# ScalarE layernorm statistics split into stages that write into the normalised-row buffer, with the ScalarE step reordered, the last step folded into the common path, and an extra edge-landing wait on VectorE

A Trainium2 kernel in raw Bass, reviewed for correctness before it was run.

## The reference

~~~python
import numpy as np
import jax
import jax.numpy as jnp
def _softmax(x, axis=-1):
    return jax.nn.softmax(x, axis=axis)
def _gelu(x):
    return jax.nn.gelu(x, approximate=True)
def _silu(x):
    return jax.nn.silu(x)
def _sigmoid(x):
    return jax.nn.sigmoid(x)
def _layernorm(x, axis=-1, eps=1e-05):
    m = jnp.mean(x, axis=axis, keepdims=True)
    v = jnp.var(x, axis=axis, keepdims=True)
    return (x - m) / jnp.sqrt(v + eps)
def _scatter_add(tgt, idx, src, axis=0):
    return tgt.at[idx].add(src)
def _segment_sum(src, seg, n):
    return jax.ops.segment_sum(src, seg, n)
kernel_name = 'mk_gnn_preln_d1_gnn_r8_a14c38'
def setup_inputs(seed: int=0):
    np.random.seed(seed)
    _w = jnp.asarray
    def _rec_inputs():
        import jax
        import jax.numpy as jnp
        _gk = jax.random.key(seed)
        x = -0.000202 + 1 * jax.random.normal(jax.random.fold_in(_gk, 1), (6250, 128), jnp.float32)
        _s = jax.random.randint(jax.random.fold_in(_gk, 2), (50000,), 0, 6250, jnp.int32)
        _d = jax.random.randint(jax.random.fold_in(_gk, 3), (50000,), 0, 6250, jnp.int32)
        _loop = jnp.arange(6250, dtype=jnp.int32)
        src = jnp.concatenate([_s, _d, _loop])
        dst = jnp.concatenate([_d, _s, _loop])
        _o = jnp.argsort(dst, stable=True)
        src = src[_o]
        dst = dst[_o]
        edge_attr_128 = -8.16379e-05 + 0.999858 * jax.random.normal(jax.random.fold_in(_gk, 12), (106250, 128), jnp.float32)
        return (x, src, dst, edge_attr_128)
    x, src, dst, edge_attr_128 = _rec_inputs()
    def _L0_gnn_setup():
        import jax, jax.numpy as jnp
        import numpy as np
        N_NODES = 6250
        N_EDGES = 100000
        F_X = 128
        F_E = 128
        HIDDEN = 512
        F_OUT = 128
        key = jax.random.key(seed)
        k1, k2, k3, k4, k5, k6 = jax.random.split(key, 6)
        nodes = jax.random.normal(k1, (N_NODES, F_X), dtype=jnp.float32)
        edge_attr = jax.random.normal(k2, (N_EDGES, F_E), dtype=jnp.float32)
        senders = jax.random.randint(k3, (N_EDGES,), 0, N_NODES, dtype=jnp.int32)
        receivers = jax.random.randint(k4, (N_EDGES,), 0, N_NODES, dtype=jnp.int32)
        W1 = jax.random.normal(k5, (F_E + F_X, HIDDEN), dtype=jnp.float32) * (1.0 / np.sqrt(F_E + F_X))
        b1 = jnp.zeros((HIDDEN,), dtype=jnp.float32)
        W2 = jax.random.normal(k6, (HIDDEN, F_OUT), dtype=jnp.float32) * (1.0 / np.sqrt(HIDDEN))
        b2 = jnp.zeros((F_OUT,), dtype=jnp.float32)
        return {'nodes': nodes, 'edge_attr': edge_attr, 'senders': senders, 'receivers': receivers, 'W1': W1, 'b1': b1, 'W2': W2, 'b2': b2}
    _L0_gnn_all = _L0_gnn_setup()
    _L0_gnn_in = {k: v for k, v in _L0_gnn_all.items() if k in ('W1', 'b1', 'W2', 'b2')}
    del _L0_gnn_all
    return {'x': x, 'src': src, 'dst': dst, 'edge_attr_128': edge_attr_128, 'L0_gnn_W1': _L0_gnn_in['W1'], 'L0_gnn_b1': _L0_gnn_in['b1'], 'L0_gnn_W2': _L0_gnn_in['W2'], 'L0_gnn_b2': _L0_gnn_in['b2']}
def reference(x, src, dst, edge_attr_128, L0_gnn_W1, L0_gnn_b1, L0_gnn_W2, L0_gnn_b2):
    import jax
    import jax.numpy as jnp
    def _L0_gnn_ref(nodes, edge_attr, senders, receivers, W1, b1, W2, b2):
        import jax, jax.numpy as jnp
        import numpy as np
        N_NODES = 6250
        N_EDGES = 100000
        F_X = 128
        F_E = 128
        HIDDEN = 512
        F_OUT = 128
        agg = jax.ops.segment_sum(edge_attr, receivers, num_segments=N_NODES)
        x = jnp.concatenate([agg, nodes], axis=1)
        h = jax.nn.relu(x @ W1 + b1)
        return h @ W2 + b2
    h = jnp.maximum(_layernorm(x, axis=-1), 0.0)
    x = x + _L0_gnn_ref(h, edge_attr_128, src, dst, L0_gnn_W1, L0_gnn_b1, L0_gnn_W2, L0_gnn_b2)
    return x
_drawn_inputs = setup_inputs
def setup_inputs(seed=0):
    import zlib
    import numpy as np
    out = dict(_drawn_inputs(seed))
    spreads = {'L0_gnn_b1': (0.0, 0.1), 'L0_gnn_b2': (0.0, 0.1)}
    factors = {}
    for name, (base, spread) in spreads.items():
        noise = np.random.default_rng([zlib.crc32(name.encode()), seed]).standard_normal(out[name].shape)
        drawn = base * np.exp(spread * noise) if base else spread * noise
        out[name] = jnp.asarray(drawn.astype(out[name].dtype))
    for name, factor in factors.items():
        out[name] = (out[name] * factor).astype(out[name].dtype)
    return out
~~~

## The kernel before

This version failed with a data race:

~~~text
RaceCondition: Single-core race (core 0)
WRITE(scratch) without proper synchronization with prior op WRITE(scratch) which is Activation instruction #9, but this WRITE is only synchronized with Activation instructions through #0.
Prior Instruction I-593 : ACT Activation wait:S[x_first_landed]>=16 out=[dt.float32@scratch_set:[[128, 128], [1, 128]], dt.float32@negmean_set:[[4, 128], [1, 1]]] in=[dt.float32@xs_set:[[6400, 128], [1, 128]], 0, -0.0078125, 0] func=ActivationFunctionType.Copy 
Current Instruction I-594 : ACT Activation out=[dt.float32@scratch_set:[[128, 128], [1, 128]], dt.float32@negmean_set+1:[[4, 128], [1, 1]]] in=[dt.float32@xs_set+128:[[6400, 128], [1, 128]], 0, -0.0078125, 0] func=ActivationFunctionType.Copy  update:S[means_ready]++1
~~~

Parts that the change does not touch are left out, as marked.

~~~python
from contextlib import ExitStack
import concourse.bass as bass
from concourse import mybir
P = 128
F32 = mybir.dt.float32
F32R = mybir.dt.float32r
BF16 = mybir.dt.bfloat16
I32 = mybir.dt.int32
ALU = mybir.AluOpType
ACT = mybir.ActivationFunctionType
AX_X = mybir.AxisListType.X
G = 5
CHUNK = P * G
W = 48
SC = 7
BLOCK = 2 * P
LEAD = 6
WIDE = 512
PARTS = [(0, 2), (2, 2), (4, 3)]
BANK = [0, 1, 2, 3, 0, 1, 2, 3, 0, 1, 2, 0, 1, 2]
PLAIN = [0, 3]
HALVED = [1, 2, 4, 5, 6]
POOLED = 6
SINCE = [next(d for d in range(1, 15) if BANK[(i - d) % 14] == BANK[i]) for i in range(14)]
def graph_layer(nc, x, dst, edge_attr, W1, b1, W2, b2, out):
    N, F = x.shape
    E = edge_attr.shape[0]
    H = W1.shape[1]
    HT = H // P
    FULL = E // CHUNK
    REST = E - FULL * CHUNK
    KREST = REST // G
    NCH = FULL + 1
    NB = -(-N // BLOCK)
    NLAST = N - (NB - 1) * BLOCK
    STEPS = NB - 1
    CA, CB = P, NCH - P
    NWIDE = -(-N // WIDE)
    assert F == P and H == HT * P and HT == 4
    assert REST == KREST * G and 0 < KREST <= P and CHUNK % REST == 0
    assert STEPS % 2 == 0 and (STEPS - 1) * SC < NCH <= STEPS * SC and NLAST % 2 == 0
    HALF_AGG = NWIDE // 2 * WIDE
    LASTC = NCH - (STEPS - 1) * SC
    assert LASTC == 6
    def width(b):
        return NLAST // 2 if isinstance(b, int) and b == NB - 1 else P
    with ExitStack() as ctx:
        def sb(name, shape, dt=F32):
            return ctx.enter_context(nc.sbuf_tensor(name, shape, dt))
        def sem(name):
            return ctx.enter_context(nc.semaphore(name))
        edges = sb("edges", [P, 2 * SC, G * F])
        aggT = sb("aggT", [P, NWIDE * WIDE])
        hT_hi = sb("hT_hi", [P, NB * BLOCK], F32R)
        hT_lo = sb("hT_lo", [P, NB * BLOCK], F32R)
        xs = sb("xs", [P, NB, 2 * F])
        relA = sb("relA", [P, CHUNK])
        relB = sb("relB", [CB, CHUNK])
        relT = sb("relT", [P, STEPS * SC, G])
        relT_h = sb("relT_h", [P, STEPS * SC, G], BF16)
        colA = sb("colA", [P, 6])
        colB = sb("colB", [CB, 6])
        limit = sb("limit", [P, 2])
        limit_i = sb("limit_i", [P, 2], I32)
        base_tab = sb("base_tab", [1, STEPS, 8], I32)
        over = sb("over", [1, 1])
        flag = sb("flag", [1, 1], I32)
        onehot = sb("onehot", [P, len(PLAIN), G, W])
        onehot_h = sb("onehot_h", [P, len(HALVED), W, G], BF16)
        rem = sb("rem", [P, len(HALVED), G * F])
        low = sb("low", [P, len(HALVED), G * F], BF16)
        iota = sb("iota", [P, WIDE])
        iota_h = sb("iota_h", [P, W, G], BF16)
        ident = sb("ident", [P, P])
        w1 = sb("w1", [P, 2, H])
        w1_hi = sb("w1_hi", [P, 2, H], F32R)
        w1_lo = sb("w1_lo", [P, 2, H], F32R)
        agg_hi = sb("agg_hi", [P, 2, BLOCK], F32R)
        agg_lo = sb("agg_lo", [P, 2, BLOCK], F32R)
        w2 = sb("w2", [P, HT, F])
        b1_row = sb("b1_row", [HT, P])
        b1_col = sb("b1_col", [P, HT])
        b2_all = sb("b2_all", [P, F])
        scratch = sb("scratch", [P, F])
        negmean = sb("negmean", [P, 2, 2])
        squares = sb("squares", [P, 2, 2])
        var = sb("var", [P, 2])
        vareps = sb("vareps", [P, 2])
        rstd = sb("rstd", [P, 2, 2])
        shift = sb("shift", [P, 2, 2])
        coef = sb("coef", [P, 3, 2])
        xn = sb("xn", [P, 2, 2, F])
        hidden = [sb(f"hidden{i}", [P, HT, BLOCK]) for i in range(2)]
        outrow = sb("outrow", [P, 2, 2 * F])
        early = [h[:, :, :].rearrange("p t n -> p (t n)").bitcast(I32) for h in hidden]
        dstA = early[0][:, 0:CHUNK]
        dstB = early[1][0:CB, 0:CHUNK]
        iota_wi = early[0][:, CHUNK:CHUNK + W * G].rearrange("p (w g) -> p w g", g=G)
        iota_i = xn[:, :, :, :].rearrange("p a b n -> p (a b n)").bitcast(I32)
        wide_hot = edges[:, 2:6, :].rearrange("p a b -> p (a b)").rearrange("p (g w) -> p g w", g=G)
        wide_dst = sb("wide_dst", [P, G])
        bank = [ctx.enter_context(nc.psum_tensor(f"bank{i}", [P, 512], F32)) for i in range(8)]
        chunk_ps = bank[0:4]
        hid_ps = bank[4:6]
        tr_ps = bank[6]
        out_ps = bank[7]
        bases_ps = bank[3]
        dst_landed = [sem(f"dst_landed{i}") for i in range(2)]
        x_first_landed = sem("x_first_landed")
        x_landed = [sem(f"x_landed{i}") for i in range(2)]
        x_last_landed = sem("x_last_landed")
        weights_landed = sem("weights_landed")
        edges_landed = [sem(f"edges_landed{i}") for i in range(2 * len(PARTS))]
        constants_ready = sem("constants_ready")
        iota_i_ready = sem("iota_i_ready")
        iota_ready = sem("iota_ready")
        agg_cleared = sem("agg_cleared")
        rel_ready = sem("rel_ready")
# ... lines 119 to 126 left out
        agg_added = sem("agg_added")
        means_ready = sem("means_ready")
        squares_ready = sem("squares_ready")
        var_step = sem("var_step")
        rstd_ready = sem("rstd_ready")
        xn_ready = sem("xn_ready")
        residual_ready = sem("residual_ready")
# ... lines 134 to 140 left out
        agg_lo_ready = sem("agg_lo_ready")
        h_turned = sem("h_turned")
        hT_hi_ready = sem("hT_hi_ready")
        hT_lo_ready = sem("hT_lo_ready")
# ... lines 145 to 164 left out
        def at(t, i, n=1):
            return t[:, bass.ds(i, n)]
        def landed(eng, s, par, q, k):
            for i, (k0, n) in enumerate(PARTS):
                if k == k0:
                    eng.wait_ge(edges_landed[par * len(PARTS) + i], 16 * (q + 1))
            if isinstance(s, int) and s == STEPS - 1 and k == LASTC - 1:
                eng.wait_ge(edges_landed[par * len(PARTS) + 2], 16 * (q + 2))
        def is_last(s):
            return isinstance(s, int) and s == STEPS - 1
        def plain(s, k):
            return k in PLAIN
        def upper(t):
            n = t.shape[-1]
            return t.bitcast(BF16)[:, 1:2 * n:2]
        def take_apart(ops, eng, k, slot, n, rem_sem, low_sem):
            i = HALVED.index(k)
# ... lines 182 to 187 left out
        def _(sp):
# ... lines 189 to 194 left out
            def load(s, par, i, refill=True):
# ... lines 196 to 198 left out
                sp.dma_start(edges[:, par * SC + k0:par * SC + k0 + n, :],
                             chunks_v[:, bass.ds(s * SC + k0, n), :]
                             ).then_inc(edges_landed[par * len(PARTS) + i], 16)
            def load_x(b, par, q):
                if not isinstance(q, int) or q > 0:
                    sp.wait_ge(x_landed[par], 16 * q)
                sp.dma_start(xs[:, bass.ds(b, 1), :], x_v[:, bass.ds(b, 1), :]).then_inc(x_landed[par], 16)
            def store(n, par, b=None):
                b = n if b is None else b
                sp.wait_ge(out_added, n + 1)
                w = width(b)
                if w == P:
                    sp.dma_start(out_v[:, bass.ds(b, 1), :], outrow[:, par:par + 1, :]).then_inc(stored[par], 16)
                else:
                    sp.dma_start(out_last_v, outrow[0:w, par, :]).then_inc(stored[par], 16)
# ... lines 214 to 220 left out
            with sp.Fori(0, 9) as m:
                for par in range(2):
# ... lines 223 to 227 left out
                    load(s, par, 2)
            s = STEPS - 2
            for i in range(len(PARTS)):
                load(s, 0, i)
            load_x(s + 1, 1, 10)
            store(s - 4, 0)
            s = STEPS - 1
            load(s, 1, 0)
            load(s, 1, 1)
# ... lines 237 to 246 left out
            with sp.If(again > 0):
                with sp.Fori(0, FULL) as c:
                    sp.wait_ge(wide_summed, c * NWIDE + 1)
                    sp.dma_start(edges[:, 0:1, :], chunks_v[:, bass.ds(c, 1), :]).then_inc(wide_landed, 16)
                sp.wait_ge(wide_summed, FULL * NWIDE + 1)
                sp.dma_start(edges[0:KREST, 0, :], rest_v).then_inc(wide_landed, 16)
# ... lines 253 to 259 left out
        def _(pool):
# ... lines 261 to 271 left out
            def layernorm(b, par):
                w = width(b)
                pool.wait_ge(squares_ready, b + 1)
                nc.gpsimd.tensor_tensor(var[0:w, :], squares[0:w, par, :], coef[0:w, 0, :], ALU.mult).then_inc(var_step, 1)
                pool.wait_ge(var_step, 3 * b + 1)
                nc.gpsimd.tensor_tensor(vareps[0:w, :], var[0:w, :], coef[0:w, 1, :], ALU.add).then_inc(var_step, 1)
                pool.wait_ge(var_step, 3 * b + 2)
                nc.gpsimd.tensor_tensor(rstd[0:w, par, :], vareps[0:w, :], coef[0:w, 2, :], ALU.pow).then_inc(var_step, 1)
                pool.wait_ge(var_step, 3 * b + 3)
                nc.gpsimd.tensor_tensor(shift[0:w, par, :], negmean[0:w, par, :], rstd[0:w, par, :],
                                        ALU.mult).then_inc(rstd_ready, 1)
            def add_b2(b):
                w = width(b)
                pool.wait_ge(xn_ready, b + 1)
                r = xs[0:w, bass.ds(b, 1), :].rearrange("p b (j f) -> p (b j) f", j=2)
                nc.gpsimd.tensor_tensor(r, r, b2_all[0:w, :].unsqueeze(1).to_broadcast([w, 2, F]),
                                        ALU.add).then_inc(residual_ready, 1)
            def finish(n, par, b, again=False):
                w = width(b)
                pool.wait_ge(out_copied, n + 1)
                pool.wait_ge(residual_ready, NB if again else b + 1)
                row = outrow[0:w, par, :]
                nc.gpsimd.tensor_tensor(row, row, xs[0:w, bass.ds(b, 1), :].rearrange("p b f -> p (b f)"),
                                        ALU.add).then_inc(out_added, 1)
            def step(s, par, q):
                landed(pool, s, par, q, 4)
                if not isinstance(s, int) or s > 0:
                    pool.wait_ge(chunk_summed, s * SC)
                take_apart(nc.gpsimd, pool, POOLED, par * SC + POOLED, s, pool_rem_ready, pool_low_ready)
                layernorm(s + 1, 1 - par)
                add_b2(s + 1)
                if not isinstance(s, int) or s >= 2:
                    finish(s - 2, par, s - 2)
            layernorm(0, 0)
            nc.gpsimd.memset(aggT[:, HALF_AGG:], 0.0).then_inc(agg_cleared, 1)
            pool.wait_ge(weights_landed, 16 * 4)
            add_b2(0)
            step(0, 0, 0)
            pool.wait_ge(w1_hi_ready, 1)
            nc.gpsimd.tensor_tensor(w1_lo[:, :, :], w1[:, :, :], w1_hi[:, :, :].bitcast(F32), ALU.subtract).then_inc(w1_ready, 1)
            step(1, 1, 0)
            step(2, 0, 1)
            step(3, 1, 1)
            with pool.Fori(2, (STEPS - 2) // 2) as m:
                step(2 * m, 0, m)
                step(2 * m + 1, 1, m)
            step(STEPS - 2, 0, (STEPS - 2) // 2)
            layernorm(NB - 1, 0)
            add_b2(NB - 1)
            for b in range(NB - 4, NB):
                finish(b, b % 2, b)
            pool.wait_ge(flag_ready, 1)
            again = pool.value_load(flag[0:1, 0:1], min_val=0, max_val=1)
            with pool.If(again > 0):
                with pool.Fori(0, (NB - 1) // 2) as i:
                    finish(NB + 2 * i, 1, 2 * i, again=True)
                    finish(NB + 2 * i + 1, 0, 2 * i + 1, again=True)
                finish(2 * NB - 1, 1, NB - 1, again=True)
        @block.scalar
        def _(act):
            act.dma_start(xs[:, 0:3, :], x_v[:, 0:3, :]).then_inc(x_first_landed, 16)
            act.dma_start(b1_row[:, :], b1.rearrange("(t p) -> t p", p=P)).then_inc(weights_landed, 16)
            act.dma_start(b2_all[:, :], b2.partition_broadcast(P)).then_inc(weights_landed, 16)
            act.dma_start(w1[:, :, :], W1.rearrange("(t p) h -> p t h", p=P)).then_inc(weights_landed, 16)
            act.dma_start(w2[:, :, :], W2.rearrange("(t p) f -> p t f", p=P)).then_inc(weights_landed, 16)
            act.dma_start(xs[0:NLAST // 2, NB - 1, :], x_last_v).then_inc(x_last_landed, 16)
            act.wait_ge(iota_i_ready, 2)
            nc.scalar.activation(iota_h[:, :, :], iota_wi[:, :, :], ACT.Copy).then_inc(iota_ready, 1)
            nc.scalar.activation(iota[:, :], iota_i[:, :], ACT.Copy).then_inc(iota_ready, 1)
            def statistics(b, par):
                w = width(b)
                row = lambda j: xs[0:w, bass.ds(b, 1), j * F:(j + 1) * F].rearrange("p b f -> p (b f)")
                for j in range(2):
                    ins = nc.scalar.activation(scratch[0:w, :], row(j), ACT.Copy, scale=-1.0 / F,
                                               accum_out=negmean[0:w, par, j:j + 1])
                ins.then_inc(means_ready, 1)
                act.wait_ge(means_ready, b + 1)
                for j in range(2):
                    ins = nc.scalar.activation(scratch[0:w, :], row(j), ACT.Square, bias=negmean[0:w, par, j:j + 1],
                                               accum_out=squares[0:w, par, j:j + 1])
                ins.then_inc(squares_ready, 1)
            def normalise(b, par):
                w = width(b)
                act.wait_ge(rstd_ready, b + 1)
                if not isinstance(b, int) or b >= 2:
                    act.wait_ge(h_turned, b - 1)
                for j in range(2):
                    ins = nc.scalar.activation(
                        xn[0:w, par, j, :], xs[0:w, bass.ds(b, 1), j * F:(j + 1) * F].rearrange("p b f -> p (b f)"),
                        ACT.Relu, bias=shift[0:w, par, j:j + 1], scale=rstd[0:w, par, j:j + 1])
                ins.then_inc(xn_ready, 1)
            def h_out(b):
                w = width(b)
                act.wait_ge(h_turned, b + 1)
                nc.scalar.activation(hT_hi[:, bass.ds(b * BLOCK, 2 * w)], tr_ps[:, 0:2 * w],
                                     ACT.Copy).then_inc(hT_hi_ready, 1)
            def copy_out(n, par, b, q):
                w = width(b)
                act.wait_ge(out_summed, n + 1)
                if not isinstance(q, int) or q > 0:
                    act.wait_ge(stored[par], 16 * q)
                nc.scalar.activation(outrow[0:w, par, :], out_ps[0:w, 0:2 * F], ACT.Copy).then_inc(out_copied, 1)
            def round_agg(n, par, b, added):
                w = width(b)
                act.wait_ge(agg_added, added)
                if not isinstance(n, int) or n >= 2:
                    act.wait_ge(hidden_summed, 2 * n - 2)
                nc.scalar.activation(agg_hi[:, par, 0:2 * w].rearrange("f (j p) -> f j p", j=2),
                                     aggT[:, bass.ds(b * BLOCK, 2 * w)].rearrange("f (p j) -> f j p", j=2),
                                     ACT.Copy).then_inc(agg_hi_ready, 1)
            def relu(n, par, b, first=False):
                w = width(b)
                for t in range(HT):
                    if t % 2 == 0:
                        act.wait_ge(hidden_summed, 2 * n + t // 2 + 1)
                    if t == 0 and not first:
                        act.wait_ge(out_summed, n - 1)
                    nc.scalar.activation(hidden[par][:, t, 0:2 * w],
                                         hid_ps[t // 2][:, (t % 2) * 2 * w:(t % 2 + 1) * 2 * w], ACT.Relu,
                                         bias=b1_col[:, t:t + 1]).then_inc(hidden_ready, 1)
            def load_x_landed(b, q):
                if b is NB - 1 and isinstance(b, int):
                    act.wait_ge(x_last_landed, 16)
                elif not isinstance(b, int) or b >= 3:
                    act.wait_ge(x_landed[q[1]], 16 * q[0])
            def step(s, par, q):
                h_out(s)
                load_x_landed(s + 1, (q, 1 - par))
                statistics(s + 1, 1 - par)
                if not isinstance(s, int) or s > 0:
                    round_agg(s - 1, 1 - par, s - 1, s * SC + 2)
                if not isinstance(s, int) or s >= 2:
                    copy_out(s - 2, par, s - 2, q - 1)
                normalise(s + 1, 1 - par)
                if not isinstance(s, int) or s > 0:
                    relu(s - 1, 1 - par, s - 1, first=isinstance(s, int) and s < 3)
            act.wait_ge(x_first_landed, 16)
            statistics(0, 0)
            normalise(0, 0)
            act.wait_ge(weights_landed, 64)
            nc.scalar.activation(w1_hi[:, :, :], w1[:, :, :], ACT.Copy).then_inc(w1_hi_ready, 1)
            step(0, 0, 0)
            act.wait_ge(columns_turned, 2)
            nc.scalar.activation(b1_col[:, :], hid_ps[0][:, 0:HT], ACT.Copy).then_inc(hidden_ready, HT)
            act.wait_ge(hidden_ready, HT)
            for s in (1, 2):
                step(s, s % 2, s // 2)
            with act.Fori(1, (STEPS - 2) // 2) as m:
                step(2 * m + 1, 1, m)
                step(2 * m + 2, 0, m + 1)
            s = STEPS - 1
            h_out(s)
            act.wait_ge(x_last_landed, 16)
            statistics(NB - 1, 0)
            round_agg(s - 1, 0, s - 1, s * SC + 2)
            copy_out(s - 2, 1, s - 2, (s - 2) // 2)
            normalise(NB - 1, 0)
            for b in (NB - 2, NB - 1):
                round_agg(b, b % 2, b, NCH)
                if b == NB - 2:
                    relu(NB - 3, 0, NB - 3)
                    h_out(NB - 1)
                    copy_out(NB - 3, 0, NB - 3, (NB - 3) // 2)
            for b in (NB - 2, NB - 1):
                relu(b, b % 2, b)
            for b in (NB - 2, NB - 1):
                copy_out(b, b % 2, b, b // 2)
            act.wait_ge(flag_ready, 1)
            again = act.value_load(flag[0:1, 0:1], min_val=0, max_val=1)
            with act.If(again > 0):
                act.wait_ge(wide_added, NCH * NWIDE + 1)
                def again_block(n, par, b, q):
                    round_agg(n, par, b, NCH)
                    relu(n, par, b)
                    copy_out(n, par, b, q)
                with act.Fori(0, (NB - 1) // 2) as i:
                    again_block(NB + 2 * i, 1, 2 * i, i + NB // 2)
                    again_block(NB + 2 * i + 1, 0, 2 * i + 1, i + NB // 2 + 1)
                again_block(2 * NB - 1, 1, NB - 1, NB - 1)
        @block.vector
        def _(dve):
            links = [0]
            def link(ins):
                links[0] += 1
                ins.then_inc(vec_step, 1)
                dve.wait_ge(vec_step, links[0])
            def build(c, s, k):
                if not plain(s, k):
                    nc.vector.tensor_tensor(
                        onehot_h[:, HALVED.index(k), :, :], at(relT_h, c).to_broadcast([P, W, G]), iota_h[:, :, :],
                        ALU.is_equal).then_inc(onehot_ready, 1)
                    return
                hot = onehot[:, PLAIN.index(k), :, :]
                nc.vector.tensor_tensor(
                    hot, at(relT, c).rearrange("p c g -> p (c g)").unsqueeze(2).to_broadcast([P, G, W]),
                    iota[:, 0:W].unsqueeze(1).to_broadcast([P, G, W]), ALU.is_equal).then_inc(onehot_ready, 1)
            def rest_of_h(b):
                w = width(b)
                dve.wait_ge(hT_hi_ready, b + 1)
                cols = bass.ds(b * BLOCK, 2 * w)
                nc.vector.tensor_tensor(hT_lo[:, cols], tr_ps[:, 0:2 * w], hT_hi[:, cols].bitcast(F32),
                                        ALU.subtract).then_inc(hT_lo_ready, 1)
            def rest_of_agg(n, par, b):
                w = width(b)
                dve.wait_ge(agg_hi_ready, n + 1)
                split = lambda t: t.rearrange("f (j p) -> f j p", j=2)
                nc.vector.tensor_tensor(split(agg_lo[:, par, 0:2 * w]),
                                        aggT[:, bass.ds(b * BLOCK, 2 * w)].rearrange("f (p j) -> f j p", j=2),
                                        split(agg_hi[:, par, 0:2 * w].bitcast(F32)), ALU.subtract).then_inc(agg_lo_ready, 1)
            def parts(s, par, q, k):
                if plain(s, k) or k == POOLED:
                    return
                landed(dve, s, par, q, [k0 for k0, _ in PARTS if k0 <= k][-1])
                take_apart(nc.vector, dve, k, par * SC + k, s * (len(HALVED) - 1) + HALVED.index(k), rem_ready, low_ready)
            def add_chunk(c, base, slot, first=False):
                dve.wait_ge(chunk_summed, c + 1)
                if not first:
                    dve.wait_ge(agg_added, c)
                win = aggT[:, bass.ds(base, W)]
                nc.vector.tensor_tensor(win, chunk_ps[BANK[slot]][:, 0:W], win, ALU.add).then_inc(agg_added, 1)
            def step(s, par, q):
                last = is_last(s)
                _, bases = nc.values_load_multi_w_load_instructions(
                    base_tab[0:1, bass.ds(s, 1), :].rearrange("a s k -> a (s k)"), engines=[dve.engine], min_val=0,
                    max_val=N - 1, skip_runtime_bounds_check_because="clamped when written")
                for k in range(LASTC if last else SC):
                    c = s * SC + k
                    if k + LEAD < SC and (not last or k + LEAD < LASTC):
                        build(c + LEAD, s, k + LEAD)
                        parts(s, par, q, k + LEAD)
                    elif not last and not (is_last(s + 1) and k + LEAD - SC >= LASTC):
                        build(c + LEAD, s + 1, k + LEAD - SC)
                        parts(s + 1, 1 - par, q + par, k + LEAD - SC)
                    add_chunk(c, bases[k], par * SC + k, first=isinstance(c, int) and c == 0)
                    if k == 2:
                        rest_of_h(s)
                    if k == 3 and (not isinstance(s, int) or s >= 1):
                        rest_of_agg(s - 1, 1 - par, s - 1)
            def turned(half, done=None):
                if half == 0:
                    nc.vector.tensor_copy(relT[:, 0:P, 0:4].rearrange("p c g -> p g c"),
                                          hid_ps[0][:, :].rearrange("p (g c) -> p g c", c=P))
                    ins = nc.vector.tensor_copy(relT[:, 0:P, 4], hid_ps[1][:, 0:P])
                else:
                    ins = nc.vector.tensor_copy(relT[:, P:NCH, :].rearrange("p c g -> p g c"),
                                                out_ps[:, 0:G * CB].rearrange("p (g c) -> p g c", c=CB))
                ins.then_inc(done, 1)
            nc.vector.memset(base_tab[:, :, :], 0)
            nc.vector.memset(aggT[:, 0:HALF_AGG], 0.0).then_inc(agg_cleared, 1)
# ... lines 521 to 527 left out
            dve.wait_ge(rel_copied, 1)
            dve.wait_ge(iota_ready, 2)
            build(0, 0, 0)
            link(nc.vector.tensor_copy(relT_h[:, 0:P, :], relT[:, 0:P, :]))
# ... lines 532 to 534 left out
            dve.wait_ge(columns_turned, 1)
            nc.vector.tensor_scalar(base_tab[:, 0:STEPS - 1, 0:SC],
                                    bases_ps[0:1, 0:(STEPS - 1) * SC].rearrange("a (s k) -> a s k", k=SC), 0.0,
                                    float(N - 1), ALU.max, ALU.min)
            nc.vector.tensor_scalar(base_tab[:, STEPS - 1, 0:LASTC], bases_ps[0:1, (STEPS - 1) * SC:NCH], 0.0,
                                    float(N - 1), ALU.max, ALU.min).then_inc(bases_ready, 1)
            dve.wait_ge(bases_ready, 1)
            dve.wait_ge(agg_cleared, 2)
            step(0, 0, 0)
            dve.wait_ge(rel_turned, 2)
            turned(1, rel_copied)
            dve.wait_ge(rel_copied, 2)
            nc.vector.tensor_copy(relT_h[:, P:NCH, :], relT[:, P:NCH, :])
            dve.wait_ge(constants_ready, 2)
            for (d, col, rel), lim in zip(halves, (limit[:, 0:1], limit[0:CB, 1:2])):
# ... lines 550 to 552 left out
                nc.vector.tensor_tensor(col[:, 4:5], col[:, 2:3], col[:, 3:4], ALU.max).then_inc(overrun_ready, 1)
            step(1, 1, 0)
            dve.wait_ge(columns_turned, 2)
            link(nc.vector.tensor_reduce(over[:, :], out_ps[0:1, 0:NCH], AX_X, ALU.max))
            nc.vector.tensor_scalar(flag[:, :], over[:, :], 0.0, None, ALU.is_gt).then_inc(flag_ready, 1)
            for s in range(2, 5):
                step(s, s % 2, s // 2)
            with dve.Fori(2, (STEPS - 4) // 2) as m:
                step(2 * m + 1, 1, m)
                step(2 * m + 2, 0, m + 1)
            for s in range(STEPS - 3, STEPS):
                step(s, s % 2, s // 2)
            rest_of_agg(NB - 2, (NB - 2) % 2, NB - 2)
            rest_of_h(NB - 1)
# ... lines 567 to 569 left out
            with dve.If(again > 0):
                for col, rel, d in ((colA, relA, dstA), (colB, relB, dstB)):
                    hot = edges[0:rel.shape[0], 1, 0:CHUNK]
                    nc.vector.tensor_scalar(hot, rel[:, :], float(W), None, ALU.is_ge).then_inc(wide_dst_ready, 1)
                    nc.vector.tensor_scalar(col[:, 5:6], col[:, 0:1], 1.0, None, ALU.add).then_inc(wide_dst_ready, 1)
                    dve.wait_ge(wide_dst_ready, 2 if rel is relA else 4)
                    nc.vector.scalar_tensor_tensor(rel[:, :], rel[:, :], col[:, 5:6], hot, ALU.add,
                                                   ALU.mult).then_inc(wide_rel_ready, 1)
                    dve.wait_ge(wide_rel_ready, 1 if rel is relA else 2)
                dve.wait_ge(wide_summed, 1)
                turned(0, rel_copied)
                turned(1, wide_added)
                def wide(c):
                    with dve.Fori(0, NWIDE) as j:
                        n = c * NWIDE + j
                        dve.wait_ge(wide_added, n + 1)
                        nc.vector.tensor_scalar(wide_dst[:, :], at(relT, c).rearrange("p c g -> p (c g)"),
                                                wide_base[:, bass.ds(j, 1)], None, ALU.subtract).then_inc(wide_dst_ready, 1)
                        dve.wait_ge(wide_dst_ready, 4 + n + 1)
                        nc.vector.tensor_tensor(wide_hot[:, :, :], wide_dst[:, :].unsqueeze(2).to_broadcast([P, G, WIDE]),
                                                iota[:, :].unsqueeze(1).to_broadcast([P, G, WIDE]),
                                                ALU.is_equal).then_inc(wide_hot_ready, 1)
                        dve.wait_ge(wide_summed, n + 2)
                        win = aggT[:, bass.ds(j * WIDE, WIDE)]
                        nc.vector.tensor_tensor(win, chunk_ps[0][:, :], win, ALU.add).then_inc(wide_added, 1)
                wide_base = xn[:, 0, 0, 0:NWIDE]
                for j in range(NWIDE):
                    nc.vector.memset(wide_base[:, j:j + 1], float(j * WIDE + 1)).then_inc(wide_rel_ready, 1)
                dve.wait_ge(wide_rel_ready, 2 + NWIDE)
                with dve.Fori(0, NCH) as c:
                    wide(c)
                with dve.Fori(0, (NB - 1) // 2) as i:
# ... lines 602 to 605 left out
        def _(pe):
            def turn_rel(half, done):
                for g in range(G):
                    if half == 0:
                        o = hid_ps[0][:, g * P:(g + 1) * P] if g < 4 else hid_ps[1][:, 0:P]
                        ins = nc.tensor.transpose(o, relA[:, g:CHUNK:G], ident[:, :])
                    else:
                        ins = nc.tensor.transpose(out_ps[:, g * CB:(g + 1) * CB], relB[:, g:CHUNK:G],
                                                  ident[0:CB, 0:CB])
                ins.then_inc(done, 1)
            def turn_columns(o, i):
                nc.tensor.transpose(o[0:1, 0:P], colA[:, i:i + 1], ident[:, :])
                return nc.tensor.transpose(o[0:1, P:NCH], colB[:, i:i + 1], ident[0:CB, 0:CB])
            def sum_chunk(c, s, par, q, k):
                kp = KREST if isinstance(c, int) and c == NCH - 1 else P
                slot = par * SC + k
                landed(pe, s, par, q, k)
                pe.wait_ge(onehot_ready, c + 1)
                if isinstance(c, int) and c == 3:
                    pe.wait_ge(bases_ready, 1)
                if not isinstance(c, int) or c >= SINCE[slot]:
                    pe.wait_ge(agg_added, c - SINCE[slot] + 1)
                sums_ps = chunk_ps[BANK[slot]][:, 0:W]
                if plain(s, k):
                    for g in range(G):
                        ins = nc.tensor.matmul(sums_ps, edges[0:kp, slot, g * F:(g + 1) * F],
                                               onehot[0:kp, PLAIN.index(k), g, :], start=(g == 0), stop=(g == G - 1))
                else:
# ... lines 634 to 639 left out
                    for g in range(G):
                        hot, cols = onehot_h[0:kp, i, :, g], slice(g * F, (g + 1) * F)
                        nc.tensor.matmul(sums_ps, high[0:kp, cols], hot, start=(g == 0), stop=False)
                        nc.tensor.matmul(sums_ps, middle[0:kp, cols], hot, start=False, stop=False)
                        ins = nc.tensor.matmul(sums_ps, low[0:kp, i, cols], hot, start=False, stop=(g == G - 1))
                ins.then_inc(chunk_summed, 1)
            def turn_x(b, par, first=False):
                w = width(b)
                pe.wait_ge(xn_ready, b + 1)
                if not first:
                    pe.wait_ge(hT_lo_ready, b)
                for j in range(2):
                    ins = nc.tensor.transpose(tr_ps[:, j * w:(j + 1) * w], xn[0:w, par, j, :], ident[0:w, 0:w])
                ins.then_inc(h_turned, 1)
            def layer1(n, par, b):
                w = width(b)
                pe.wait_ge(agg_lo_ready, n + 1)
                for t in range(HT):
# ... lines 658 to 660 left out
                    cols = slice(t * P, (t + 1) * P)
                    here = bass.ds(b * BLOCK, 2 * w)
                    products = ((w1_hi, 1, hT_hi[:, here]), (w1_hi, 1, hT_lo[:, here]), (w1_lo, 1, hT_hi[:, here]),
                                (w1_hi, 0, agg_hi[:, par, 0:2 * w]), (w1_hi, 0, agg_lo[:, par, 0:2 * w]),
# ... lines 665 to 667 left out
                    if t % 2 == 1:
                        ins.then_inc(hidden_summed, 1)
            def layer2(n, par, b):
                w = width(b)
                if not isinstance(n, int) or n > 0:
                    pe.wait_ge(out_copied, n)
                for j in range(2):
                    for t in range(HT):
                        if j == 0:
                            pe.wait_ge(hidden_ready, (n + 1) * HT + t + 1)
                        ins = nc.tensor.matmul(out_ps[0:w, j * F:(j + 1) * F], hidden[par][:, t, j * w:(j + 1) * w],
                                               w2[:, t, :], start=(t == 0), stop=(t == HT - 1))
                ins.then_inc(out_summed, 1)
            def step(s, par, q):
                for k in range(LASTC if is_last(s) else SC):
                    sum_chunk(s * SC + k, s, par, q, k)
# ... lines 684 to 719 left out
            with pe.If(again > 0):
# ... lines 721 to 724 left out
                def wide(c, kp):
                    with pe.Fori(0, NWIDE) as j:
# ... lines 727 to 729 left out
                        for g in range(G):
                            ins = nc.tensor.matmul(chunk_ps[0][:, :], edges[0:kp, 0, g * F:(g + 1) * F],
                                                   wide_hot[0:kp, g, :], start=(g == 0), stop=(g == G - 1))
                        ins.then_inc(wide_summed, 1)
                with pe.Fori(0, FULL) as c:
                    wide(c, P)
# ... lines 736 to 743 left out
_INS = ["x", "dst", "edge_attr_128", "L0_gnn_W1", "L0_gnn_b1", "L0_gnn_W2", "L0_gnn_b2"]
def kernel(**inputs):
# ... lines 746 to 751 left out
    for name in _INS:
        a = _np.ascontiguousarray(inputs[name])
        arrays[f"in_{name}"] = a
        args.append(nc.dram_tensor(f"in_{name}", a.shape, _mybir.dt.from_np(a.dtype), kind="ExternalInput").ap())
    out = nc.dram_tensor("out_rows", inputs["x"].shape, F32, kind="ExternalOutput").ap()
# ... lines 757 to 760 left out
~~~

## The change

The two statistics passes per block need an elementwise output that nobody reads. Instead of one shared scratch tile they now use the slots of `xn` that `normalise` fills afterwards, so the two rows of a block never share an output. The stages become `means`, `sum_squares` and `normalise`, with the semaphore waits moved into `step` and other ScalarE work placed between the stages. The final step uses the same `step` function, and VectorE also waits for the short last edge chunk before splitting it.

~~~diff
--- before.py
+++ after.py
@@ -80,9 +80,8 @@
         w2 = sb("w2", [P, HT, F])
         b1_row = sb("b1_row", [HT, P])
         b1_col = sb("b1_col", [P, HT])
         b2_all = sb("b2_all", [P, F])
-        scratch = sb("scratch", [P, F])
         negmean = sb("negmean", [P, 2, 2])
         squares = sb("squares", [P, 2, 2])
         var = sb("var", [P, 2])
         vareps = sb("vareps", [P, 2])
@@ -337,25 +336,24 @@
             act.dma_start(xs[0:NLAST // 2, NB - 1, :], x_last_v).then_inc(x_last_landed, 16)
             act.wait_ge(iota_i_ready, 2)
             nc.scalar.activation(iota_h[:, :, :], iota_wi[:, :, :], ACT.Copy).then_inc(iota_ready, 1)
             nc.scalar.activation(iota[:, :], iota_i[:, :], ACT.Copy).then_inc(iota_ready, 1)
-            def statistics(b, par):
-                w = width(b)
-                row = lambda j: xs[0:w, bass.ds(b, 1), j * F:(j + 1) * F].rearrange("p b f -> p (b f)")
+            def row_of_x(b, j):
+                return xs[0:width(b), bass.ds(b, 1), j * F:(j + 1) * F].rearrange("p b f -> p (b f)")
+            def means(b, par):
+                w = width(b)
                 for j in range(2):
-                    ins = nc.scalar.activation(scratch[0:w, :], row(j), ACT.Copy, scale=-1.0 / F,
+                    ins = nc.scalar.activation(xn[0:w, par, j, :], row_of_x(b, j), ACT.Copy, scale=-1.0 / F,
                                                accum_out=negmean[0:w, par, j:j + 1])
                 ins.then_inc(means_ready, 1)
-                act.wait_ge(means_ready, b + 1)
+            def sum_squares(b, par):
+                w = width(b)
                 for j in range(2):
-                    ins = nc.scalar.activation(scratch[0:w, :], row(j), ACT.Square, bias=negmean[0:w, par, j:j + 1],
-                                               accum_out=squares[0:w, par, j:j + 1])
+                    ins = nc.scalar.activation(xn[0:w, par, j, :], row_of_x(b, j), ACT.Square,
+                                               bias=negmean[0:w, par, j:j + 1], accum_out=squares[0:w, par, j:j + 1])
                 ins.then_inc(squares_ready, 1)
             def normalise(b, par):
                 w = width(b)
-                act.wait_ge(rstd_ready, b + 1)
-                if not isinstance(b, int) or b >= 2:
-                    act.wait_ge(h_turned, b - 1)
                 for j in range(2):
                     ins = nc.scalar.activation(
                         xn[0:w, par, j, :], xs[0:w, bass.ds(b, 1), j * F:(j + 1) * F].rearrange("p b f -> p (b f)"),
                         ACT.Relu, bias=shift[0:w, par, j:j + 1], scale=rstd[0:w, par, j:j + 1])
@@ -388,26 +386,33 @@
                         act.wait_ge(out_summed, n - 1)
                     nc.scalar.activation(hidden[par][:, t, 0:2 * w],
                                          hid_ps[t // 2][:, (t % 2) * 2 * w:(t % 2 + 1) * 2 * w], ACT.Relu,
                                          bias=b1_col[:, t:t + 1]).then_inc(hidden_ready, 1)
-            def load_x_landed(b, q):
-                if b is NB - 1 and isinstance(b, int):
+            def step(s, par, q):
+                if is_last(s):
                     act.wait_ge(x_last_landed, 16)
-                elif not isinstance(b, int) or b >= 3:
-                    act.wait_ge(x_landed[q[1]], 16 * q[0])
-            def step(s, par, q):
+                elif not isinstance(s, int) or s >= 2:
+                    act.wait_ge(x_landed[1 - par], 16 * q)
                 h_out(s)
-                load_x_landed(s + 1, (q, 1 - par))
-                statistics(s + 1, 1 - par)
+                means(s + 1, 1 - par)
+                act.wait_ge(means_ready, s + 2)
                 if not isinstance(s, int) or s > 0:
                     round_agg(s - 1, 1 - par, s - 1, s * SC + 2)
+                sum_squares(s + 1, 1 - par)
+                act.wait_ge(rstd_ready, s + 2)
                 if not isinstance(s, int) or s >= 2:
                     copy_out(s - 2, par, s - 2, q - 1)
                 normalise(s + 1, 1 - par)
+                if is_last(s):
+                    round_agg(s, par, s, NCH)
                 if not isinstance(s, int) or s > 0:
                     relu(s - 1, 1 - par, s - 1, first=isinstance(s, int) and s < 3)
+            act.wait_ge(iota_ready, 2)
             act.wait_ge(x_first_landed, 16)
-            statistics(0, 0)
+            means(0, 0)
+            act.wait_ge(means_ready, 1)
+            sum_squares(0, 0)
+            act.wait_ge(rstd_ready, 1)
             normalise(0, 0)
             act.wait_ge(weights_landed, 64)
             nc.scalar.activation(w1_hi[:, :, :], w1[:, :, :], ACT.Copy).then_inc(w1_hi_ready, 1)
             step(0, 0, 0)
@@ -418,21 +423,12 @@
                 step(s, s % 2, s // 2)
             with act.Fori(1, (STEPS - 2) // 2) as m:
                 step(2 * m + 1, 1, m)
                 step(2 * m + 2, 0, m + 1)
-            s = STEPS - 1
-            h_out(s)
-            act.wait_ge(x_last_landed, 16)
-            statistics(NB - 1, 0)
-            round_agg(s - 1, 0, s - 1, s * SC + 2)
-            copy_out(s - 2, 1, s - 2, (s - 2) // 2)
-            normalise(NB - 1, 0)
-            for b in (NB - 2, NB - 1):
-                round_agg(b, b % 2, b, NCH)
-                if b == NB - 2:
-                    relu(NB - 3, 0, NB - 3)
-                    h_out(NB - 1)
-                    copy_out(NB - 3, 0, NB - 3, (NB - 3) // 2)
+            step(STEPS - 1, 1, (STEPS - 1) // 2)
+            h_out(NB - 1)
+            copy_out(NB - 3, 0, NB - 3, (NB - 3) // 2)
+            round_agg(NB - 1, 0, NB - 1, NCH)
             for b in (NB - 2, NB - 1):
                 relu(b, b % 2, b)
             for b in (NB - 2, NB - 1):
                 copy_out(b, b % 2, b, b // 2)
@@ -481,8 +477,9 @@
             def parts(s, par, q, k):
                 if plain(s, k) or k == POOLED:
                     return
                 landed(dve, s, par, q, [k0 for k0, _ in PARTS if k0 <= k][-1])
+                landed(dve, s, par, q, k)
                 take_apart(nc.vector, dve, k, par * SC + k, s * (len(HALVED) - 1) + HALVED.index(k), rem_ready, low_ready)
             def add_chunk(c, base, slot, first=False):
                 dve.wait_ge(chunk_summed, c + 1)
                 if not first:
~~~

## The check

The check is the build for the chip, then a run in the instruction-level simulator with its race detector on. The run must end, and the outputs must be finite and agree with the reference within bounds. The ways it can end:

A. it passes
B. a data race: two accesses to the same memory (SBUF, PSUM or DRAM) that nothing orders, a PSUM bank conflict among them
C. a semaphore race: a wait that different increments can meet, or an increment or clear that is not ordered with a wait and can change what the wait sees
D. deadlock or hang: instructions wait on each other for ever, whether the build finds the cycle, the simulator stops, or the run times out
E. NaN or inf turns up in an output or on the way
F. wrong values: finite, but they differ from the reference by more than the check allows
G. a read of memory that was never written or still holds another tile's data, or an access out of bounds
H. the build refuses the kernel: no space, an operand or instruction that the hardware rules do not allow, or a check of the builder such as low-precision accumulation
I. the chip stops the program with an error

## The review, before the run

**The reported race.** The two Copy activations of one block both wrote `scratch[0:w, :]` with no wait between them. They now write `xn[0:w, par, j, :]`, disjoint in `j`, and their accumulator outputs are disjoint columns of `negmean`.

`sum_squares` rewrites the same slots after `act.wait_ge(means_ready, s + 2)`. Block b = s+1 is the (s+2)th increment, and it sits on the second activation, so both are covered. `normalise` rewrites them after `act.wait_ge(rstd_ready, s + 2)`. GpSimd raises that only after `squares_ready >= b + 1`, so the wait reaches back through both Square activations. Block 0 has the same waits with value 1.

**`xn` against TensorE.** `normalise` lost its `h_turned` wait, but the first write is now earlier, in `means(s + 1, 1 - par)`. Before it, `h_out(s)` waits `h_turned >= s + 1`. The last reader of that half is `turn_x(s - 1)`, which needs only s. Safe.

**`xn` against `iota_i`.** `iota_i` is a bitcast of all of `xn`, and `means(0, 0)` now writes it before any GpSimd round trip. The new `act.wait_ge(iota_ready, 2)` covers the ScalarE copy that reads it. `iota_i_ready >= 2` covers the GpSimd writes. No visible code reads `iota_i` elsewhere. The fallback's `wide_base` comes after `rest_of_h(NB-1)`.

**Small statistics tiles.** `negmean[par]` and `squares[par]` of block b-2 were consumed before `rstd_ready >= b-1`, which ScalarE has already waited for. `rstd` and `shift` are rewritten after `squares_ready >= b+1`, an increment that follows `normalise(b-2)` on ScalarE. The `var` and `vareps` chain uses `var_step` 3b+1 to 3b+3.

**x landing counts.** Block 3 is s=2, q=1: `x_landed[1] >= 16`. Block 23 is s=22, q=11: 176, the eleventh odd load. Block 22 needs 160, the tenth even load. Block 24 uses `x_last_landed`. These equal the old values. The wait now precedes `h_out(s)`. The visible SP work for step s depends on chunks of s-2 and on `store(s-4)`, not on `h_out(s)`.

**Deadlock from the reorder.**
- `sum_squares(s+1)` now follows `round_agg(s-1)`, which needs `agg_added >= 7s+2`. VectorE reaches that at k=1 of its step s, before `rest_of_h(s)` at k=2, and without GpSimd's `layernorm(s+1)`.
- `copy_out(s-2)` now follows the `rstd_ready` wait. GpSimd reaches `layernorm(s+1)` before its own `finish(s-2)`, so no cycle appears.

**Last step.** With STEPS=24 and NB=25, `step(23, 1, 11)` gives `round_agg(22, 0, 22, 163)`, `copy_out(21, 1, 21, 10)`, `normalise(24, 0)`, `round_agg(23, 1, 23, 167)` and `relu(22, 0, 22)`. Then come `h_out(24)`, `copy_out(22, ...)` and `round_agg(24, ...)`. The old tail had these in the same order, with `hidden_summed` at 44 and 46.

**VectorE wait.** In step 22, k=6, `parts(23, 1, 11, 5)` waits `edges_landed[5] >= 192`, then 208. Odd steps give 12 loads of 16, and the short chunk makes 13. TensorE already waits for the same 208. The load should need slot 12 freed by step 21, not chunk 160, which VectorE has not yet added. Stale rows above KREST=2 in that slot are initialised and excluded by `kp`.

**Numerics.** Sum of -x/128, then the sum of (x-mean)², scaled, plus eps, to the power -0.5: correct. Per the Trainium skill's "ScalarE: Activation LUTs", bias and scale are applied before the function, as `normalise` needs. The last block uses w=53 in every stage.

**Shapes and names.** `is_last` is in scope and false for loop values. No visible use of `scratch`, `statistics` or `load_x_landed` remains.

**Least trusted place.** The earlier run stopped at its tenth ScalarE instruction, so everything later went unchecked. The weak points are outside the visible text:
- how SP orders the two last loads that share `edges_landed[5]`;
- what orders the `coef` fills before GpSimd reads them;
- the early reuse of `out_ps` between the `over` reduction and `layer2(0)`.

A. 64%, B. 16%, C. 4%, D. 6%, E. 1%, F. 5%, G. 2%, H. 1%, I. 1%

Forecast: A.

## The result

The version passed the check.

## Why

**The reported race.** The earlier run stopped on two Copy activations that both wrote `scratch`, the second synchronized only "with Activation instructions through #0". `means` now writes `xn[0:w, par, j, :]`, so the two share no bytes. Their accumulator columns of `negmean` were already separate. The pass confirms that this pair no longer conflicts.

**Rewriting the same `xn` slots.** Each slot is written three times per block. Between the Copy and the Square stands `act.wait_ge(means_ready, s + 2)`. Block s+1 gives increment s+2, carried by its second Copy.

Between the Square and the Relu stands `act.wait_ge(rstd_ready, s + 2)`. GpSimd raises it only after `pool.wait_ge(squares_ready, b + 1)` and the `var_step` chain. Dropping the first wait would leave the Squares unordered behind the Copies, in `xn` and in the `negmean` bias (not run). The Trainium skill's "VectorE: DVE Perf Modes" reports a ScalarE accumulator result read stale when the next instruction took it as `scale` with no semaphore.

**`xn` as `iota_i`.** `iota_i` covers all 512 columns of `xn`, and `means(0, 0)` now writes there before any trip through GpSimd. The line `act.wait_ge(iota_ready, 2)` orders that write behind the ScalarE read of `iota_i`. Before the change, ScalarE's first write to `xn` came after the `rstd_ready` wait, so the chain through GpSimd covered it. The old message shows that no wait had covered recent ScalarE instructions at that point, so moving the output without this line would probably have traded one race for another (not run).

**`xn` against the transposes.** Block s+1 reuses the half that `turn_x(s - 1)` read, which needs `h_turned >= s`. `h_out(s)` waits for s+1, and `h_out(s - 1)` had already waited for s. The wait removed from `normalise` was therefore redundant.

**The new order.** `sum_squares(s + 1)` now stands behind `round_agg(s - 1)`, which waits for `agg_added >= 7s + 2`. VectorE reaches that at k=1 of step s, before `rest_of_h(s)` at k=2. GpSimd splits slot 6 of step s before it enters `layernorm(s + 1)`, and it runs that before `finish(s - 2)`. In the visible code neither VectorE's first two chunks of step s nor that split needs the delayed Squares; `layernorm(s + 1)` does, and it stands behind the split. Putting `round_agg` before `h_out` would not, by the visible code, have closed a cycle at 7s+2 alone. Raising its count to 7s+4 ahead of `h_out` would have, because VectorE stops in `rest_of_h(s)` at 7s+3 (not run).

**The last step.** STEPS=24 and NB=25, so `step(23, 1, 11)` makes `round_agg(22)` wait for 163, `copy_out(21)` for 160 on `stored[1]`, and `round_agg(23)` for 167. The old tail used these same counts.

**The short chunk.** Odd steps make 12 loads on `edges_landed[5]`, which is 192. The old VectorE wait stopped there. The added `landed(dve, s, par, q, k)` asks for 208 at k=5, as TensorE already did. No run shows a race at this place, because the earlier one ended long before it.

**Not settled.** One pass does not show which added waits were necessary. SP's last loads, part of the TensorE step order and the body of `take_apart` are left out above. For those, the pass is the evidence and not the reading.

## On a chip

The Trainium skill's "DMA: Bandwidth & Descriptors" warns that two DMAs in flight on one semaphore can meet a wait with mixed partial increments. The wait of 192 on `edges_landed[5]` at k=4 of the last step is open to that unless SP's order, left out above, keeps the two loads apart; 208 at k=5 is the full count. Nothing shown is a run on a chip.

## The review in hindsight

The forecast was right. The deciding step was treating the move into `xn` as a new tenant in a shared buffer. The review listed the other users in the visible text: it closed `turn_x`, the `iota_i` alias and `normalise` itself each with a wait and its count, and placed the fallback's `wide_base` after `rest_of_h(NB-1)`. It also worked the last step through with real numbers instead of trusting the folded tail.

One step was right but could have named an earlier wait. For the removed `h_turned` wait it relied on `h_out(s)`; `h_out(s - 1)` had already waited for the required value, so the edge has a full step of slack. The comparison of the old and new tails lists only calls whose order is unchanged and does not say that the Squares of block 24 moved behind `round_agg(22)`, although the general argument on `round_agg` covers that move.

The 16% on a data race rested on places outside the visible text that the change did not touch. That was reasonable, since the earlier run stopped near the start and had cleared none of them.

## What to carry to other kernels

When a throwaway output moves into an existing buffer, list every tenant of that buffer, bitcast views included, and find the wait that orders the new, earlier first write behind each earlier tenant, and the later tenants behind the new writes. A race report at the start of a run clears nothing after it, so count the later waits as if they had never been checked. When a wait is removed, look for an earlier wait on the same engine that already reached the value. When work is moved behind another wait, check that the engine satisfying that wait does not need the moved work, directly or through another engine.
